# A change to a kernel

A Trainium2 kernel in raw Bass. Each change is traced through the code before it is run; then its result is given, and at the end why.

## The inputs

From the reference program:

~~~python
kernel_name = 'mk_prb_d2_jaxref_r8_67abf5'
~~~

The reference program's inputs, by name, type and shape:

~~~text
L0_attn_x_q: float32 [16, 256, 128]
L0_attn_w_q: float32 [16, 64, 128]
L0_attn_w_k: float32 [16, 64, 128]
L0_attn_w_v: float32 [16, 64, 128]
L0_attn_w_o: float32 [1024, 128]
L0_ffn_router_w: float32 [8, 128]
L0_ffn_w_gate: float32 [8, 128, 512]
L0_ffn_w_up: float32 [8, 128, 512]
L0_ffn_w_down: float32 [8, 512, 128]
L1_attn_Wq: float32 [128, 128]
L1_attn_Wk: float32 [128, 128]
L1_attn_Wv: float32 [256, 128]
L1_attn_Wg: float32 [256, 128]
L1_attn_Wo: float32 [128, 256]
L1_attn_gnorm_w: float32 [64]
L1_ffn_Wqkv: float32 [6, 128, 3072]
L1_ffn_q_scale: float32 [6, 64]
L1_ffn_k_scale: float32 [6, 64]
L1_ffn_Wo: float32 [6, 1024, 128]
L1_ffn_ln_g: float32 [6, 128]
L1_ffn_ln_b: float32 [6, 128]
L1_ffn_W1: float32 [6, 128, 682]
L1_ffn_b1: float32 [6, 682]
L1_ffn_W2: float32 [6, 341, 128]
L1_ffn_b2: float32 [6, 128]
~~~

## The kernel

This version passes the check below. Parts that the changes do not touch are left out, as marked.

~~~python
from contextlib import ExitStack
import numpy as np
import concourse.bass as bass
from concourse import mybir
F32 = mybir.dt.float32
BF16 = mybir.dt.bfloat16
ACT = mybir.ActivationFunctionType
ALU = mybir.AluOpType
AX = mybir.AxisListType
P = 128
SEQS, TOKENS, D = 16, 256, 128
BLOCKS = SEQS * TOKENS // P
BPS = TOKENS // P
LN_EPS = 1e-5
MASKED = -1e30
LN_EXP = "natural_log_exp_and_others"
CONSTS = {}
_at = 0
for _name, _n in (("ident", P), ("causal", 3 * P), ("rank", 256), ("ret_cos", 512), ("ret_sin", 512),
                  ("ret_decay", 4 * 3 * P), ("rotary", 512), ("band", 512), ("band_prev", 512)):
    CONSTS[_name] = (_at, _n)
    _at += _n
N_CONST = _at
def const_tables():
# ... lines 25 to 31 left out
    parts["rank"] = np.tile(8.0 - np.arange(8), (P, 32))
# ... lines 33 to 36 left out
class Memory:
    def __init__(self, nc, stack, phase):
        self.nc, self.stack, self.phase = nc, stack, phase
    def sb(self, name, shape, dt=F32):
        return self.stack.enter_context(self.nc.sbuf_tensor(f"{self.phase}_{name}", shape, dt))
    def banks(self):
        return [self.stack.enter_context(self.nc.psum_tensor(f"{self.phase}_bank{i}", [P, 512], F32)) for i in range(8)]
    def sem(self, name):
        return self.stack.enter_context(self.nc.semaphore(f"{self.phase}_{name}"))
# ... lines 46 to 62 left out
        def _(sp):
            if x_dram is not None:
                x_view = x_dram.rearrange("s (b p) f -> p (s b) f", p=P)
                for g in range(groups):
                    ks = slice(g * per, (g + 1) * per)
                    sp.dma_start(x1[:, ks, :], x_view[:, ks, :]).then_inc(x_in[g], 16)
                sp.dma_start(const[:, :], const_dram).then_inc(const_in, 16)
        @block.gpsimd
        def _(pool):
            if x_dram is not None:
                pool.memset(eps[:, :], LN_EPS).then_inc(eps_done, 1)
# ... lines 74 to 97 left out
        def _(pe):
            if x_dram is not None:
                pe.wait_ge(const_in, 16)
            ident = const[:, slice_of("ident")]
            for k in range(BLOCKS):
                pe.wait_ge(xn_done, k + 1)
                last = nc.tensor.transpose(bank[k // 4][:, k % 4 * P:(k % 4 + 1) * P], xn[:, k, :], ident)
                if k % 4 == 3:
                    last.then_inc(turned, 1)
        @block.scalar
        def _(act):
            if x_dram is not None:
                act.wait_ge(eps_done, 1)
            for g in range(groups):
                act.wait_ge(mv_done, g + 1)
                nc.scalar.activation(std[:, g * per:(g + 1) * per], mv[:, g * per:(g + 1) * per, 1],
                                     ACT.Sqrt, bias=eps[:, 0:1]).then_inc(std_done, 1)
            for q in range(8):
                act.wait_ge(turned, q + 1)
                nc.scalar.activation(xn_t[:, q * 512:(q + 1) * 512], bank[q][:, :], ACT.Copy).then_inc(copied, 1)
def slice_of(name):
    at, n = CONSTS[name]
    return slice(at, at + n)
A_HEADS, A_DIM = 16, 64
A_CHUNKS = A_HEADS // 2
A_WIDE = A_HEADS * A_DIM
def causal_attention(nc, wq_dram, wk_dram, wv_dram, wo_dram, x1, xn_t, ident_f, ident_b, causal_b,
                     for_later):
    with ExitStack() as stack:
# ... lines 127 to 151 left out
        H, C = A_HEADS, A_CHUNKS
        @block.sync
        def _(sp):
            for w, dram in ((wq, wq_dram), (wk, wk_dram), (wv, wv_dram)):
                sp.dma_start(w[:, :], dram).then_inc(w_in, 16)
            sp.dma_start(wo[:, :, :], wo_dram.rearrange("(c p) f -> p c f", p=P)).then_inc(w_in, 16)
            for i, (tile, dram) in enumerate(for_later):
                sp.dma_start(tile, dram).then_inc(later_in, 16)
            sp.wait_ge(later_in, 16 * len(for_later))
        @block.gpsimd
        def _(pool):
            nc.gpsimd.memset(q_even[A_DIM:P, :, :], 0.0).then_inc(zeros_done, 1)
            pool.wait_ge(zeros_done, 1)
            nc.gpsimd.memset(q_odd[0:A_DIM, :, :], 0.0).then_inc(zeros_done, 1)
            pool.wait_ge(zeros_done, 2)
            nc.gpsimd.tensor_copy(xs[:, :], xn_t[:, 0:TOKENS]).then_inc(xs_ready, 1)
            with pool.Fori(1, SEQS) as s:
                pool.wait_ge(v_psum, s * 4)
                nc.gpsimd.tensor_copy(xs[:, :], xn_t[:, bass.ds(s * TOKENS, TOKENS)]).then_inc(xs_ready, 1)
        @block.tensor
        def _(pe):
            def project_qk(n, c, first=False):
                if c >= 2:
                    pe.wait_ge(qk_act if c % 2 == 0 else qk_dve, n * (C // 2) + c // 2)
                elif not first:
                    pe.wait_ge(v_act if c % 2 == 0 else v_dve, n * 2)
                    pe.wait_ge(added, n * BPS)
                for i, w in enumerate((wq, wk)):
                    last = nc.tensor.matmul(proj_bank[c % 2][:, i * TOKENS:(i + 1) * TOKENS],
                                            w[:, c * P:(c + 1) * P], xs[:, :], start=True, stop=True)
                last.then_inc(qk_psum, 1)
            def project_v(n, u):
                if u < 2:
                    pe.wait_ge(qk_act if u == 0 else qk_dve, (n + 1) * (C // 2))
                else:
                    pe.wait_ge(v_act if u % 2 == 0 else v_dve, n * 2 + u // 2)
                last = nc.tensor.matmul(proj_bank[u % 2][:, :], xs[:, u // 2 * P:(u // 2 + 1) * P],
                                        wv[:, u % 2 * 512:(u % 2 + 1) * 512], start=True, stop=True)
                last.then_inc(v_psum, 1)
            def job(s, ahead):
                for t in range(H + 3):
                    if t < H:
                        c = t // 2
                        if t % 2 == 0:
                            pe.wait_ge(qk_act if c % 2 == 0 else qk_dve, s * (C // 2) + c // 2 + 1)
                        pe.wait_ge(exp_done, s * H + t)
                        sc, q = score_bank[t % 2], (q_even, q_odd)[t % 2]
# ... lines 199 to 250 left out
        def copy_qk(copy, c, done):
            src = proj_bank[c % 2]
            copy(q_even[0:A_DIM, c, :], src[0:A_DIM, 0:TOKENS], A_DIM ** -0.5)
            copy(q_odd[A_DIM:P, c, :], src[A_DIM:P, 0:TOKENS], A_DIM ** -0.5)
            copy(k_t[:, c, :], src[:, TOKENS:2 * TOKENS], 1.0).then_inc(done, 1)
        @block.scalar
        def _(act):
            def copy(out, src, scale):
                return nc.scalar.activation(out, src, ACT.Copy, scale=scale)
# ... lines 260 to 282 left out
            def copy_v(n):
                for u in (0, 2):
                    act.wait_ge(v_psum, n * 4 + u + 1)
                    nc.scalar.activation(v[:, u // 2, 0:512], proj_bank[0][:, :], ACT.Copy).then_inc(v_act, 1)
# ... lines 287 to 297 left out
            def copy(out, src, scale):
                return nc.vector.tensor_scalar(out, src, scale, None, ALU.mult)
# ... lines 300 to 331 left out
            def copy_v(n):
                for u in (1, 3):
                    dve.wait_ge(v_psum, n * 4 + u + 1)
                    nc.vector.tensor_copy(v[:, u // 2, 512:1024], proj_bank[1][:, :]).then_inc(v_dve, 1)
# ... lines 336 to 344 left out
EXPERTS, D_FF = 8, 512
FC = D_FF // P
def mixture_of_experts(nc, router_dram, x1, xn_t, const, wg, wu, wd):
    NB, E = BLOCKS, EXPERTS
    TC = 4
    CHUNKS = NB // TC
    with ExitStack() as stack:
# ... lines 352 to 365 left out
        ROUTE_STEPS = 16
        @block.sync
        def _(sp):
            sp.dma_start(rw[:, :], router_dram).then_inc(rw_in, 16)
        @block.gpsimd
        def _(pool):
            nc.gpsimd.tensor_copy(xs[:, :], xn_t[:, 0:TC * P]).then_inc(xs_ready, 1)
            with pool.Fori(1, CHUNKS) as n:
                pool.wait_ge(up_psum, n * E * FC)
                nc.gpsimd.tensor_copy(xs[:, :], xn_t[:, bass.ds(n * (TC * P), TC * P)]).then_inc(xs_ready, 1)
        @block.tensor
        def _(pe):
            def down(n, e):
                pe.wait_ge(hid_done, (n * E + e + 1) * FC)
                pe.wait_ge(added, (n * E + e - 1) * TC + 2 * TC)
                for b in range(TC):
                    for c in range(FC):
                        last = nc.tensor.matmul(down_bank[e % 2][:, b * P:(b + 1) * P], hid[:, e % 2, c, b * P:(b + 1) * P],
                                                wd[:, e, c, :], start=c == 0, stop=c == FC - 1)
                last.then_inc(down_psum, 1)
# ... lines 386 to 406 left out
        def _(act):
            act.wait_ge(route, 2)
            nc.scalar.activation(small["expo"][:, :, :], small["below"][:, :, :], ACT.Exp).then_inc(expo_done, 1)
            act.sem_inc(gate_done, 2)
            with act.Fori(0, CHUNKS) as n:
                for i in range(E * FC):
                    act.wait_ge(gate_psum, n * (E * FC) + i + 1)
                    if i >= 2:
                        act.wait_ge(hid_done, n * (E * FC) + i - 1)
                    nc.scalar.activation(gate[:, i % 2, :], gate_bank[i % 2][:, :], ACT.Silu).then_inc(gate_done, 1)
# ... lines 417 to 419 left out
            def over_experts(t):
                return t[:, :].unsqueeze(2).broadcast_to([P, NB, E])
# ... lines 422 to 457 left out
            def add_expert(n, e):
                dve.wait_ge(down_psum, n * E + e + 1)
                dve.wait_ge(added, (n * E + e) * TC + TC)
                for b in range(TC):
                    dst = x1[:, bass.ds(n * TC + b, 1), :].rearrange("p o f -> p (o f)")
                    w = s["weight"][:, bass.ds(n * TC + b, 1), e]
                    v.scalar_tensor_tensor(dst, down_bank[e % 2][:, b * P:(b + 1) * P], w, dst, ALU.mult, ALU.add).then_inc(added, 1)
# ... lines 465 to 477 left out
R_HEADS, R_DK, R_DV = 4, 32, 64
# ... lines 479 to 497 left out
def retention(nc, wqkv_dram, wg_dram, wo_dram, gnorm_dram, x1, xn_t, const, eps):
    V_WIDE = R_HEADS * R_DV
    with ExitStack() as stack:
# ... lines 501 to 534 left out
        NBH = BPS * R_HEADS
        @block.sync
        def _(sp):
            sp.dma_start(wqkv[:, :], wqkv_dram).then_inc(w_in, 16)
            sp.dma_start(wg[:, :], wg_dram).then_inc(w_in, 16)
            sp.dma_start(wo[:, :, :], wo_dram.rearrange("(c p) f -> p c f", p=P)).then_inc(w_in, 16)
            sp.dma_start(gnorm[:, :], gnorm_dram.partition_broadcast(P)).then_inc(w_in, 16)
        @block.gpsimd
        def _(pool):
            nc.gpsimd.memset(q_t[:, :, :], 0.0).then_inc(zeroed, 1)
            cos = const[:, slice_of("ret_cos")].rearrange("p (b n) -> p b n", b=BPS)
            def job(s):
                pool.wait_ge(qkv_psum, s * BPS + 1)
                nc.gpsimd.tensor_copy(xs[:, :], xn_t[:, bass.ds(s * TOKENS, TOKENS)]).then_inc(xs_ready, 1)
                pool.wait_ge(raw_ready, BPS * (s + 1))
                nc.gpsimd.tensor_tensor(part1[:, :, :], raw[:, :, :], cos, ALU.mult).then_inc(part1_done, 1)
            with pool.Fori(0, SEQS) as s:
                job(s)
# ... lines 553 to 634 left out
            def halves(t, which):
                return t.rearrange("p b (n two d) -> p two (b n) d", two=2, d=hd)[:, which]
# ... lines 637 to 666 left out
LAYERS, HEADS, DIM, WINDOW = 6, 16, 64, 32
PAIRS = HEADS // 2
HIDDEN = 341
H_ROWS = (128, 128, 85)
QK_SCALE = 8.0
VEC = {"ln_g": 0, "ln_b": 1, "b2": 2, "b_a": 3, "b_gate": 6}
N_VEC = 9
# ... lines 674 to 686 left out
def band_masks():
    i, j = np.arange(P)[:, None], np.arange(P)[None, :]
    own = np.where((j <= i) & (i - j <= WINDOW), 0.0, MASKED)
    before = np.where(i <= j[:, 0:WINDOW], 0.0, MASKED)
    return {"band": np.tile(own, (1, 4)), "band_prev": np.tile(before, (1, HEADS))}
def transformer(nc, t, y_t, const, ident_f, ident_b, eps):
    with ExitStack() as stack:
# ... lines 694 to 728 left out
        S = {n: m.sem(n) for n in (
# ... lines 730 to 738 left out
        K = 8
        def jobs(eng, body, ffn_alone, layer_start):
            with eng.Fori(0, LAYERS) as layer:
                layer_start(layer)
                body(layer, 0, layer * SEQS, False, True)
                with eng.Fori(1, SEQS - 1) as s:
                    body(layer, s, layer * SEQS + s, True, True)
                body(layer, SEQS - 1, layer * SEQS + SEQS - 1, True, False)
                ffn_alone(layer * SEQS + SEQS - 1)
        def plain_wait(eng):
            eng.wait_ge(S["zeroed"], 7)
        def units_of(slot, J):
            return 8 * J + 5 + slot, 1 if slot < 3 or slot == 7 else 0, (slot + 1) % 4
        def has_unit(slot, has_next):
            return 0 <= slot < (K if has_next else 3)
        def first_unit(u, J):
            return 8 * J + u, u // 4, u % 4
        def y_tokens(s, start, n):
            return y_t[:, bass.ds(s * TOKENS + start, n)]
# ... lines 758 to 776 left out
        def _(pool):
# ... lines 778 to 790 left out
            g.memset(ln_q[:, 1:2], float(8 * np.log(2.0))).then_inc(S["zeroed"], 1)
            pool.wait_ge(S["zeroed"], 7)
            h = D // 2
            def carry_wait():
                g.tensor_tensor(carrier[0:h, :], ones[0:h, 0:1], ones[0:h, 0:1], ALU.mult)
            def products_written(pairs, extra=0):
                pool.wait_ge(S["part1_done"], 2 * pairs + extra)
                pool.wait_ge(S["k_scaled"], pairs)
            def load_xs(s, J, b):
                pool.wait_ge(S["v_psum"], 4 * J + 2 * b + 1)
                carry_wait()
                g.tensor_copy(xs[0:h, b, :], y_t[0:h, bass.ds(s * TOKENS + b * P, P)]).then_inc(S["xs_ready"], 1)
                if b == 0:
                    g.tensor_copy(xs[h:D, 0, 1:P], y_t[h:D, bass.ds(s * TOKENS, P - 1)]).then_inc(S["xs_ready"], 1)
                else:
                    g.tensor_copy(xs[h:D, 1, :], y_t[h:D, bass.ds(s * TOKENS + P - 1, P)]).then_inc(S["xs_ready"], 1)
                pool.wait_ge(S["xs_ready"], 4 * J + 2 * b + 2)
            def unit(U, b, u):
                kind = u % 2
                pool.wait_ge(S["raw_ready"], U + 1)
                pool.wait_ge(S["rot_done"], U + 1)
                src = raw[:, u % 2, :].rearrange("p (n d) -> p n d", d=DIM)
                cos = table[:, b, 2 * kind, :].unsqueeze(1).broadcast_to([P, 8, DIM])
                g.tensor_tensor(part1[:, u % 2, :].rearrange("p (n d) -> p n d", d=DIM), src, cos, ALU.mult).then_inc(S["part1_done"], 1)
            def scale_k(U, b, u):
                pool.wait_ge(S["rot_done"], U + 3)
                pool.wait_ge(S["inv_norm_done"], U + 1)
                r = rot[:, u, :].rearrange("p (n d) -> p n d", d=DIM)
                g.tensor_tensor(r, r, norm2[:, b, u, :].unsqueeze(2).broadcast_to([P, 8, DIM]), ALU.mult).then_inc(S["k_scaled"], 1)
            def load_xf(s, J):
                pool.wait_ge(S["centred_done"], J + 1)
                pool.wait_ge(S["y_added"], J + 1)
                carry_wait()
                g.tensor_copy(xf[0:h, :], y_t[0:h, bass.ds(s * TOKENS, TOKENS)]).then_inc(S["xf_ready"], 1)
                g.tensor_copy(xf[h:D, 1:TOKENS], y_t[h:D, bass.ds(s * TOKENS, TOKENS - 1)]).then_inc(S["xf_ready"], 1)
                pool.wait_ge(S["xf_ready"], 2 * J + 2)
            def body(layer, s, J, has_ffn, has_next):
                for slot in range(K + 1):
                    if slot == 1 and has_ffn:
                        products_written(4 * J + 2, 2)
                        load_xf(s - 1, J - 1)
                    if slot == 2 and has_next:
                        products_written(4 * J + 3, 1)
                        load_xs(s + 1, J + 1, 0)
                    if has_unit(slot, has_next):
                        unit(*units_of(slot, J))
                    if slot % 2 and has_unit(slot - 1, has_next):
                        scale_k(*units_of(slot - 1, J))
                    if slot == 4 and has_next:
                        products_written(4 * J + 4, 2)
                        load_xs(s + 1, J + 1, 1)
            def layer_start(layer):
                J = layer * SEQS
                pool.wait_ge(S["ffn_added"], J + 1)
                load_xs(0, J, 0)
                load_xs(0, J, 1)
                pool.wait_ge(S["table_done"], layer + 2)
                for u in range(5):
                    unit(*first_unit(u, J))
                    if u in (2, 4):
                        scale_k(*first_unit(u - 1, J))
            def ffn_alone(F):
                products_written(4 * F + 4)
                load_xf(SEQS - 1, F)
            jobs(pool, body, ffn_alone, layer_start)
        @block.tensor
        def _(pe):
            mm = nc.tensor.matmul
            def unit_project(U, b, u, first=False):
                if not first:
                    pe.wait_ge(S["raw_ready"], U)
                half = u // 2
                at = (u % 2) * HEADS * DIM + half * 512
                mm(unit_bank[:, :], xs[:, b, :], wqkv[:, at:at + 512], start=True, stop=True).then_inc(S["unit_psum"], 1)
            def unit_turn(U, b, u, J_unit):
                if u % 2:
                    pe.wait_ge(S["k_scaled"], 4 * J_unit + 2 * b + u // 2 + 1)
                else:
                    pe.wait_ge(S["rot_done"], U + 3)
                if u % 2:
                    pe.wait_ge(S["q_even_sb"], 4 * J_unit + 2 * b + u // 2 + 2)
                    pe.wait_ge(S["q_odd_sb"], 4 * J_unit + 2 * b + u // 2 + 2)
                else:
                    pe.wait_ge(S["k_sb"], 4 * J_unit + 2 * b + u // 2 + 1)
                for i in range(4):
                    last = nc.tensor.transpose(q_turn_bank[:, i * P:(i + 1) * P], rot[:, u, i * P:(i + 1) * P], ident_f)
                last.then_inc(S["unit_turned"], 1)
            def v_project(J, u):
                b, half = u // 2, u % 2
                if u:
                    pe.wait_ge(S["v_sb"], 4 * J + u)
                at = 2 * HEADS * DIM + half * 512
                mm(v_bank[:, :], xs[:, b, :], wqkv[:, at:at + 512], start=True, stop=True).then_inc(S["v_psum"], 1)
            def scores(J, k):
                b, g4 = k // 4, k % 4
                if k % 2 == 0:
                    n = 4 * J + 2 * b + g4 // 2 + 1 + 1
                    pe.wait_ge(S["q_even_sb"], n)
                    pe.wait_ge(S["q_odd_sb"], n)
                    pe.wait_ge(S["k_sb"], n)
                pe.wait_ge(S["exp_done"], K * J + k - 1 + 2)
                sc = score_bank[k % 2]
                mm(sc[:, :], ident_b[:, :], band_b[:, :], start=True, stop=False)
                for i in range(4):
                    h = 4 * g4 + i
                    q = (q_even, q_odd)[h % 2]
                    tok = slice(b * P, (b + 1) * P)
                    last = mm(sc[:, i * P:(i + 1) * P], q[:, h // 2, tok], k_t[:, h // 2, tok], start=False, stop=i == 3)
                last.then_inc(S["scores_psum"], 1)
            def scores_before(J, has_ffn):
                for name in ("q_even_sb", "q_odd_sb"):
                    pe.wait_ge(S[name], 4 * J + 2 + 2 + 1)
                if has_ffn:
                    pe.wait_ge(S["ln_var_done"], J)
                else:
                    pe.wait_ge(S["ffn_added"], J + 1)
                mm(misc_bank[0:WINDOW, :], ident_b[:, 0:WINDOW], prev_b[:, :], start=True, stop=False)
                for h in range(HEADS):
                    q = (q_even, q_odd)[h % 2]
                    last = mm(misc_bank[0:WINDOW, h * WINDOW:(h + 1) * WINDOW], q[:, h // 2, P:P + WINDOW],
                              k_t[:, h // 2, P - WINDOW:P], start=False, stop=h == HEADS - 1)
                last.then_inc(S["prev_psum"], 1)
            def turn_probs(J, k):
                pe.wait_ge(S["probs_ready"], K * J + k + 1)
                pe.wait_ge(S["turned_sb"], K * J + k + 1)
                for i in range(4):
                    last = nc.tensor.transpose(p_turn_bank[:, i * P:(i + 1) * P], probs[:, k % 4, i, :], ident_f)
                last.then_inc(S["turned"], 1)
            def outputs(J, k):
                b, g4 = k // 4, k % 4
                if k % 2 == 0:
                    pe.wait_ge(S["o_sb"], 4 * J + k // 2 + 1)
                    pe.wait_ge(S["v_sb"], 4 * J + 2 * b + (k % 4) // 2 + 1)
                pe.wait_ge(S["turned_sb"], K * J + k + 2)
                if b:
                    pe.wait_ge(S["prev_turned"], 4 * J + k - 4 + 1)
                for i in range(4):
                    h = 4 * g4 + i
                    rows = slice(h % 2 * DIM, (h % 2 + 1) * DIM)
                    at = (h // 2 % 4) * P
                    hd = slice(h * DIM, (h + 1) * DIM)
                    last = mm(out_bank[rows, at:at + P], v[:, b, hd], probs_t[:, k % 2, i * P:(i + 1) * P], start=True, stop=b == 0)
                    if b:
                        last = mm(out_bank[rows, at:at + WINDOW], v[P - WINDOW:P, 0, hd],
                                  probs_prev_t[P - WINDOW:P, g4, i * WINDOW:(i + 1) * WINDOW], start=False, stop=True)
                last.then_inc(S["out_psum"], 1)
            def project_out(J):
                pe.wait_ge(S["o_sb"], 4 * J + 4 + 1)
                pe.wait_ge(S["ffn_added"], J + 1)
                for c in range(PAIRS):
                    last = mm(misc_bank[:, 0:TOKENS], wo[:, c, :], o_t[:, c, :], start=c == 0, stop=c == PAIRS - 1)
                last.then_inc(S["wo_psum"], 1)
            def ffn_mean(F):
                pe.wait_ge(S["xf_ready"], 2 * F + 2)
                mm(misc_bank[:, 0:TOKENS], ones[:, :], xf[:, :], start=True, stop=True).then_inc(S["mean_psum"], 1)
            def ffn_var(F):
                pe.wait_ge(S["sq_f_done"], F + 1)
                mm(misc_bank[:, 0:TOKENS], ones[:, :], sq_f[:, :], start=True, stop=True).then_inc(S["var_psum"], 1)
            def ffn_w1(F, c):
                rows = H_ROWS[c]
                if c == 0:
                    pe.wait_ge(S["xn_f_done"], F + 1)
                if c == 2:
                    pe.wait_ge(S["hid_done"], 3 * F + 1)
                for i in range(2):
                    at = i * HIDDEN + c * P
                    last = mm(w1_bank[c][0:rows, i * TOKENS:(i + 1) * TOKENS], w1[:, at:at + rows], xn_f[:, :], start=True, stop=True)
                last.then_inc(S["w1_psum"], 1)
            def ffn_w2(F):
                pe.wait_ge(S["hid_done"], 3 * F + 3)
                for c, rows in enumerate(H_ROWS):
                    last = mm(misc_bank[:, 0:TOKENS], w2[0:rows, c, :], hid[0:rows, c, :], start=c == 0, stop=c == 2)
                last.then_inc(S["w2_psum"], 1)
            def next_unit(k, J):
                if k in (3, 7):
                    pe.wait_ge(S["xs_ready"], 4 * J + (6 if k == 3 else 8))
                unit_project(*units_of(k, J))
            def body(layer, s, J, has_ffn, has_next):
                next_unit(0, J)
                for k in range(K + 3):
                    if k < K:
                        scores(J, k)
                    if k == 4:
                        scores_before(J, has_ffn)
                    if 2 <= k < K + 2:
                        turn_probs(J, k - 2)
                    if k == 3 and has_ffn:
                        ffn_var(J - 1)
                    if k < 4:
                        v_project(J, k)
                    if has_unit(k - 2, has_next):
                        U, b, u = units_of(k - 2, J)
                        unit_turn(U, b, u, J if k - 2 < 3 else J + 1)
                    if k == 0 and has_ffn:
                        project_out(J - 1)
                    if k == K and has_ffn:
                        pe.wait_ge(S["raw_ready"], 8 * J + (13 if has_next else 8))
                        ffn_w1(J - 1, 1)
                    if k == K + 2 and has_ffn:
                        ffn_w2(J - 1)
                    if k >= 3:
                        outputs(J, k - 3)
                    if k == K + 1 and has_ffn:
                        ffn_w1(J - 1, 2)
                    if has_unit(k + 1, has_next):
                        next_unit(k + 1, J)
                    if k == K - 1 and has_ffn:
                        pe.wait_ge(S["v_sb"], 4 * J + 4)
                        ffn_w1(J - 1, 0)
                    if k == 1 and has_ffn:
                        ffn_mean(J - 1)
            def layer_start(layer):
                J = layer * SEQS
                pe.wait_ge(S["wqkv_in"], 16 * (layer + 1))
                pe.wait_ge(S["xs_ready"], 4 * J + 4)
                for u in range(7):
                    if u < 5:
                        unit_project(*first_unit(u, J), first=u == 0)
                    if u >= 2:
                        unit_turn(*first_unit(u - 2, J), J)
                plain_wait(pe)
                pe.wait_ge(S["wo_in"], 16 * (layer + 1))
                pe.wait_ge(S["ffn_in"], 16 * 5 * (layer + 1))
            def ffn_alone(F):
                project_out(F)
                ffn_mean(F)
                ffn_var(F)
                for c in range(3):
                    ffn_w1(F, c)
                ffn_w2(F)
                plain_wait(pe)
                pe.wait_ge(S["ffn_added"], F + 2)
            pe.sem_inc(S["v_psum"], 3)
            pe.sem_inc(S["wo_psum"], 1)
            pe.wait_ge(S["const_done"], 2)
            pe.wait_ge(S["zeroed"], 7)
            jobs(pe, body, ffn_alone, layer_start)
        @block.scalar
        def _(act):
            a = nc.scalar.activation
            def unit_copy(U, b, u):
                act.wait_ge(S["unit_psum"], U + 1)
                act.wait_ge(S["rot_done"], U + 1)
                a(raw[:, u % 2, :], unit_bank[:, :], ACT.Copy)
                a(sq[:, u % 2, :], unit_bank[:, :], ACT.Square).then_inc(S["raw_ready"], 1)
            def unit_norm(U, b, u):
                act.wait_ge(S["norm2_done"], 2 * U + 2)
                a(ln_n[:, u % 2, :], norm2[:, b, u, :], ACT.Ln, scale=2.0 ** 16).then_inc(S["ln_n_done"], 1)
                act.wait_ge(S["ln_n_done"], U + 1)
                a(norm2[:, b, u, :], ln_n[:, u % 2, :], ACT.Exp, scale=-0.5, bias=ln_q[:, u % 2:u % 2 + 1]).then_inc(S["inv_norm_done"], 1)
            def unit_out(U, b, u):
                act.wait_ge(S["unit_turned"], U + 1 + 4)
                src = q_turn_bank[:, :].rearrange("p (c t) -> p c t", t=P)
                pairs, tok = slice(u // 2 * 4, u // 2 * 4 + 4), slice(b * P, (b + 1) * P)
                if u % 2:
                    a(k_t[:, pairs, tok], src, ACT.Copy).then_inc(S["k_sb"], 1)
                else:
                    a(q_even[0:DIM, pairs, tok], src[0:DIM], ACT.Copy).then_inc(S["q_even_sb"], 1)
            def v_copy(J, u):
                act.wait_ge(S["v_psum"], 4 * J + u + 1 + 3)
                b, half = u // 2, u % 2
                a(v[:, b, half * 512:(half + 1) * 512], v_bank[:, :], ACT.Copy).then_inc(S["v_sb"], 1)
            def exps(J, k):
                b, g4 = k // 4, k % 4
                act.wait_ge(S["neg_top_done"], K * J + k + 1)
                for i in range(4):
                    h = 4 * g4 + i
                    last = a(probs[:, k % 4, i, :], score_bank[k % 2][:, i * P:(i + 1) * P], ACT.Exp,
                             scale=norm2[:, b, h // 8 * 2, h % 8:h % 8 + 1], bias=neg_top[:, k, i:i + 1],
                             accum_out=sums[:, k, i:i + 1])
                last.then_inc(S["exp_done"], 1)
                if b:
                    act.wait_ge(S["arg_ready"], 4 * J + g4 + 1)
                    a(probs_prev[:, g4, :, :], arg_prev[:, g4, :, :], ACT.Exp).then_inc(S["exp_prev_done"], 1)
            def turned_copy(J, k):
                act.wait_ge(S["turned"], K * J + k + 1)
                a(probs_t[:, k % 2, :], p_turn_bank[:, :], ACT.Copy).then_inc(S["turned_sb"], 1)
            def ffn_square(F):
                act.wait_ge(S["centred_done"], F + 2)
                a(sq_f[:, :], centred[:, :], ACT.Square).then_inc(S["sq_f_done"], 1)
            def ffn_rstd(F):
                act.wait_ge(S["var_psum"], F + 1)
                a(ln_var[:, :], misc_bank[:, 0:TOKENS], ACT.Ln, bias=eps[:, 0:1]).then_inc(S["ln_var_done"], 1)
                act.wait_ge(S["ln_var_done"], F + 1)
                a(rstd_f[:, :], ln_var[:, :], ACT.Exp, scale=-0.5).then_inc(S["rstd_f_done"], 1)
            def ffn_gelu(F, c):
                rows = H_ROWS[c]
                act.wait_ge(S["w1_psum"], 3 * F + c + 1)
                a(gelu[0:rows, c, :], w1_bank[c][0:rows, TOKENS:2 * TOKENS], ACT.Gelu,
                  bias=vec[0:rows, VEC["b_gate"] + c:VEC["b_gate"] + c + 1]).then_inc(S["gelu_done"], 1)
            def body(layer, s, J, has_ffn, has_next):
                for k in range(K + 2):
                    if has_unit(k, has_next):
                        unit_copy(*units_of(k, J))
                    if k >= 2:
                        turned_copy(J, k - 2)
                    if has_unit(k - 1, has_next):
                        unit_norm(*units_of(k - 1, J))
                    if k < K:
                        exps(J, k)
                    if k < 4:
                        v_copy(J, k)
                    if k == 2 and has_ffn:
                        ffn_square(J - 1)
                    if k == 3 and has_ffn:
                        ffn_rstd(J - 1)
                    if has_unit(k - 2, has_next):
                        unit_out(*units_of(k - 2, J))
                    if k == K and has_ffn:
                        ffn_gelu(J - 1, 0)
                        ffn_gelu(J - 1, 1)
                    if k == K + 1 and has_ffn:
                        ffn_gelu(J - 1, 2)
                        nc.scalar.preload_act_table_set(LN_EXP)
            def layer_start(layer):
                J = layer * SEQS
                for u in range(7):
                    if u < 5:
                        unit_copy(*first_unit(u, J))
                    if 1 <= u <= 5:
                        unit_norm(*first_unit(u - 1, J))
                    if u >= 2:
                        unit_out(*first_unit(u - 2, J))
            def ffn_alone(F):
                ffn_square(F)
                ffn_rstd(F)
                for c in range(3):
                    ffn_gelu(F, c)
                nc.scalar.preload_act_table_set(LN_EXP)
            nc.scalar.preload_act_table_set(LN_EXP)
            act.sem_inc(S["exp_done"], 2)
            act.sem_inc(S["turned_sb"], 1)
            act.sem_inc(S["k_sb"], 1)
            act.sem_inc(S["q_even_sb"], 1)
            act.wait_ge(S["zeroed"], 7)
            jobs(act, body, ffn_alone, layer_start)
        @block.vector
        def _(dve):
            w = nc.vector
            hd = DIM // 2
            def unit_rotate(U, b, u):
                kind, slot = u % 2, u % 2
                dve.wait_ge(S["raw_ready"], U + 1)
                w.tensor_reduce(norm2[:, b, u, :], sq[:, slot, :].rearrange("p (n d) -> p n d", d=DIM), AX.X, ALU.add
                                ).then_inc(S["norm2_done"], 1)
                src = raw[:, slot, :].rearrange("p (n two d) -> p two n d", two=2, d=hd)
                dst = part2[:, slot, :].rearrange("p (n two d) -> p two n d", two=2, d=hd)
                for o in range(2):
                    sin = table[:, b, 2 * kind + 1, o * hd:(o + 1) * hd].unsqueeze(1).broadcast_to([P, 8, hd])
                    last = w.tensor_tensor(dst[:, o], src[:, 1 - o], sin, ALU.mult)
                last.then_inc(S["part2_done"], 1)
                dve.wait_ge(S["norm2_done"], 2 * U + 1)
                w.tensor_scalar(norm2[:, b, u, :], norm2[:, b, u, :], 1e-24, None, ALU.max).then_inc(S["norm2_done"], 1)
                dve.wait_ge(S["part2_done"], U + 1)
                dve.wait_ge(S["part1_done"], U + 1)
                dve.wait_ge(S["unit_turned"], U + 1)
                w.tensor_tensor(rot[:, u, :], part1[:, slot, :], part2[:, slot, :], ALU.add).then_inc(S["rot_done"], 1)
            def unit_out(U, b, u):
                if u % 2 == 0:
                    dve.wait_ge(S["unit_turned"], U + 1 + 4)
                    src = q_turn_bank[:, :].rearrange("p (c t) -> p c t", t=P)
                    w.tensor_copy(q_odd[DIM:P, u // 2 * 4:u // 2 * 4 + 4, b * P:(b + 1) * P], src[DIM:P]).then_inc(S["q_odd_sb"], 1)
            def maxima(J, k):
                b, g4 = k // 4, k % 4
                dve.wait_ge(S["scores_psum"], K * J + k + 1)
                last = w.tensor_reduce(top[:, k, :], score_bank[k % 2][:, :].rearrange("p (n j) -> p n j", j=P), AX.X, ALU.max)
                if b:
                    dve.wait_ge(S["prev_psum"], J + 1)
                    before = misc_bank[0:WINDOW, g4 * P:(g4 + 1) * P].rearrange("p (n j) -> p n j", j=WINDOW)
                    last = w.tensor_reduce(top_prev[:, g4, :], before, AX.X, ALU.max)
                last.then_inc(S["top_done"], 1)
                dve.wait_ge(S["top_done"], K * J + k + 1)
                if b:
                    w.tensor_tensor(top[0:WINDOW, k, :], top[0:WINDOW, k, :], top_prev[:, g4, :], ALU.max).then_inc(S["top_joined"], 1)
                    dve.wait_ge(S["top_joined"], 4 * J + g4 + 1)
                inv_q = norm2[:, b, g4 // 2 * 2, g4 % 2 * 4:g4 % 2 * 4 + 4]
                w.scalar_tensor_tensor(neg_top[:, k, :], top[:, k, :], -1.0, inv_q, ALU.mult, ALU.mult).then_inc(S["neg_top_done"], 1)
                if b:
                    w.tensor_tensor(arg_prev[:, g4, :, :], before, inv_q[0:WINDOW].unsqueeze(2).broadcast_to([WINDOW, 4, WINDOW]),
                                    ALU.mult).then_inc(S["arg_scaled"], 1)
                    dve.wait_ge(S["arg_scaled"], 4 * J + g4 + 1 + 1)
                    dve.wait_ge(S["neg_top_done"], K * J + k + 1)
                    w.tensor_tensor(arg_prev[:, g4, :, :], arg_prev[:, g4, :, :],
                                    neg_top[0:WINDOW, k, :].unsqueeze(2).broadcast_to([WINDOW, 4, WINDOW]), ALU.add).then_inc(S["arg_ready"], 1)
            def normalise_probs(J, k):
                b, g4 = k // 4, k % 4
                dve.wait_ge(S["exp_done"], K * J + k + 1 + 2)
                if b:
                    dve.wait_ge(S["exp_prev_done"], 4 * J + g4 + 1)
                    w.tensor_reduce(sum_prev[:, g4, :], probs_prev[:, g4, :, :], AX.X, ALU.add).then_inc(S["sum_prev_done"], 1)
                    dve.wait_ge(S["sum_prev_done"], 4 * J + g4 + 1)
                    w.tensor_tensor(sums[0:WINDOW, k, :], sums[0:WINDOW, k, :], sum_prev[:, g4, :], ALU.add).then_inc(S["sums_joined"], 1)
                    dve.wait_ge(S["sums_joined"], 4 * J + g4 + 1)
                w.reciprocal(inv[:, k, :], sums[:, k, :]).then_inc(S["inv_done"], 1)
                dve.wait_ge(S["inv_done"], K * J + k + 1)
                w.tensor_tensor(probs[:, k % 4, :, :], probs[:, k % 4, :, :], inv[:, k, :].unsqueeze(2).broadcast_to([P, 4, P]),
                                ALU.mult).then_inc(S["probs_ready"], 1)
                if b:
                    w.tensor_tensor(probs_prev[:, g4, :, :], probs_prev[:, g4, :, :],
                                    inv[0:WINDOW, k, :].unsqueeze(2).broadcast_to([WINDOW, 4, WINDOW]), ALU.mult).then_inc(S["prev_normed"], 1)
                    dve.wait_ge(S["prev_normed"], 4 * J + g4 + 1)
                    w.transpose(probs_prev_t[P - WINDOW:P, g4, :], probs_prev[:, g4, :, :].rearrange("p n j -> p (n j)")).then_inc(S["prev_turned"], 1)
            def out_copy(J, f):
                dve.wait_ge(S["out_psum"], K * J + 2 * f + 2)
                b, half = f // 2, f % 2
                w.tensor_copy(o_t[:, 4 * half:4 * half + 4, b * P:(b + 1) * P], out_bank[:, :].rearrange("p (c t) -> p c t", t=P)
                              ).then_inc(S["o_sb"], 1)
            def residual(s, J):
                dve.wait_ge(S["wo_psum"], J + 2)
                dst = y_tokens(s, 0, TOKENS)
                w.tensor_tensor(dst, misc_bank[:, 0:TOKENS], dst, ALU.add).then_inc(S["y_added"], 1)
            def ffn_centre(F):
                dve.wait_ge(S["mean_psum"], F + 1)
                w.tensor_tensor(centred[:, :], xf[:, :], misc_bank[:, 0:TOKENS], ALU.subtract).then_inc(S["centred_done"], 1)
            def ffn_norm(F):
                dve.wait_ge(S["rstd_f_done"], F + 1)
                w.scalar_tensor_tensor(scaled[:, :], centred[:, :], vec[:, VEC["ln_g"]:VEC["ln_g"] + 1], rstd_f[:, :],
                                       ALU.mult, ALU.mult).then_inc(S["scaled_done"], 1)
                dve.wait_ge(S["scaled_done"], F + 1)
                w.tensor_scalar(xn_f[:, :], scaled[:, :], vec[:, VEC["ln_b"]:VEC["ln_b"] + 1], None, ALU.add).then_inc(S["xn_f_done"], 1)
            def ffn_hidden(F, c):
                rows = H_ROWS[c]
                dve.wait_ge(S["gelu_done"], 3 * F + c + 1)
                w.scalar_tensor_tensor(hid[0:rows, c, :], w1_bank[c][0:rows, 0:TOKENS], vec[0:rows, VEC["b_a"] + c:VEC["b_a"] + c + 1],
                                       gelu[0:rows, c, :], ALU.add, ALU.mult).then_inc(S["hid_done"], 1)
            def ffn_add(s, F):
                dve.wait_ge(S["w2_psum"], F + 1)
                dst = y_tokens(s, 0, TOKENS)
                w.scalar_tensor_tensor(dst, misc_bank[:, 0:TOKENS], vec[:, VEC["b2"]:VEC["b2"] + 1], dst, ALU.add, ALU.add
                                       ).then_inc(S["ffn_added"], 1)
            def body(layer, s, J, has_ffn, has_next):
                for k in range(K + 3):
                    if k < K:
                        maxima(J, k)
                    if 1 <= k <= K:
                        normalise_probs(J, k - 1)
                    if k == 0 and has_ffn:
                        residual(s - 1, J - 1)
                    if k == 2 and has_ffn:
                        ffn_centre(J - 1)
                    if has_unit(k, has_next):
                        unit_rotate(*units_of(k, J))
                    if has_unit(k - 2, has_next):
                        unit_out(*units_of(k - 2, J))
                    if k == 4 and has_ffn:
                        ffn_norm(J - 1)
                    if k == K and has_ffn:
                        ffn_hidden(J - 1, 0)
                        ffn_hidden(J - 1, 1)
                    if k == K + 1 and has_ffn:
                        ffn_hidden(J - 1, 2)
                    if k == K + 2 and has_ffn:
                        ffn_add(s - 1, J - 1)
                    if k >= 4 and k % 2 == 0:
                        out_copy(J, (k - 4) // 2)
            def layer_start(layer):
                J = layer * SEQS
                dve.wait_ge(S["scales_in"], 16 * (layer + 1))
                for b in range(BPS):
                    base = const[:, slice_of("rotary")].rearrange("p (b n) -> p b n", b=BPS)[:, b, :]
                    last = w.tensor_tensor(table[:, b, :, :].rearrange("p a d -> p (a d)"), base, qk_scales[:, :], ALU.mult)
                last.then_inc(S["table_done"], 1)
                dve.wait_ge(S["table_done"], layer + 2)
                for u in range(7):
                    if u < 5:
                        unit_rotate(*first_unit(u, J))
                    if u >= 2:
                        unit_out(*first_unit(u - 2, J))
                dve.wait_ge(S["ffn_in"], 16 * 5 * (layer + 1))
            def ffn_alone(F):
                residual(SEQS - 1, F)
                ffn_centre(F)
                ffn_norm(F)
                for c in range(3):
                    ffn_hidden(F, c)
                ffn_add(SEQS - 1, F)
            w.tensor_copy(band_b[:, :], const[:, slice_of("band")]).then_inc(S["const_done"], 1)
            w.tensor_copy(prev_b[:, :], const[:, slice_of("band_prev")]).then_inc(S["const_done"], 1)
            for name, n in (("rot_done", 2), ("unit_turned", 4), ("q_odd_sb", 1), ("o_sb", 1), ("table_done", 1),
                            ("ffn_added", 1), ("centred_done", 1), ("arg_scaled", 1)):
                dve.sem_inc(S[name], n)
            dve.wait_ge(S["zeroed"], 7)
            jobs(dve, body, ffn_alone, layer_start)
def add_transposed(nc, x1, y_t, ident):
    with ExitStack() as stack:
        m = Memory(nc, stack, "last")
        bank = m.banks()
        turned, added = m.sem("turned"), m.sem("added")
        block = stack.enter_context(nc.Block())
        @block.tensor
        def _(pe):
            for k in range(BLOCKS):
                last = nc.tensor.transpose(bank[k // 4][:, k % 4 * P:(k % 4 + 1) * P], y_t[:, k * P:(k + 1) * P], ident)
                if k % 4 == 3:
                    last.then_inc(turned, 1)
        @block.vector
        def _(dve):
            for q in range(8):
                dve.wait_ge(turned, q + 1)
                dst = x1[:, 4 * q:4 * q + 4, :]
                nc.vector.tensor_tensor(dst, bank[q][:, :].rearrange("p (k f) -> p k f", f=D), dst, ALU.add).then_inc(added, 1)
def store_output(nc, x1, out_dram):
    with ExitStack() as stack:
        m = Memory(nc, stack, "store")
        stored = m.sem("stored")
        block = stack.enter_context(nc.Block())
        view = out_dram.rearrange("s (b p) f -> p (s b) f", p=P)
        @block.sync
        def _(sp):
            sp.dma_start(view, x1[:, :, :]).then_inc(stored, 16)
            sp.wait_ge(stored, 16)
def program(nc, t, out):
    with ExitStack() as stack:
        m = Memory(nc, stack, "main")
        x1 = m.sb("x1", [P, BLOCKS, D])
        xn_t = m.sb("xn_t", [P, SEQS * TOKENS])
        const = m.sb("const", [P, N_CONST])
        eps = m.sb("eps", [P, 1])
        ident_b = m.sb("ident_b", [P, P], BF16)
        ident_f = const[:, slice_of("ident")]
        with ExitStack() as first_layer:
            f = Memory(nc, first_layer, "layer0")
            causal_b = f.sb("causal_b", [P, 3 * P], BF16)
            wg, wu = (f.sb(n, [P, EXPERTS, D_FF]) for n in ("wg", "wu"))
            wd = f.sb("wd", [P, EXPERTS, FC, D])
            normalise(nc, "norm0", x1, xn_t, const, eps, t["x"], t["const"], ((ident_b, "ident"), (causal_b, "causal")))
            causal_attention(nc, t["wq"], t["wk"], t["wv"], t["wo"], x1, xn_t, ident_f, ident_b, causal_b,
                             ((wg[:, :, :], t["moe_gate"].rearrange("e p n -> p e n")), (wu[:, :, :], t["moe_up"].rearrange("e p n -> p e n")),
                              (wd[:, :, :, :], t["moe_down"].rearrange("e (c p) n -> p e c n", p=P))))
            mixture_of_experts(nc, t["router"], x1, xn_t, const, wg, wu, wd)
        normalise(nc, "norm1", x1, xn_t, const, eps)
        retention(nc, t["ret_qkv"], t["ret_g"], t["ret_o"], t["ret_gnorm"], x1, xn_t, const, eps)
        transformer(nc, t, xn_t, const, ident_f, ident_b, eps)
        add_transposed(nc, x1, xn_t, ident_f)
        store_output(nc, x1, out)
def kernel(**inputs):
    import concourse.bacc as bacc
    from concourse.bass_utils import run_bass_kernel_spmd
    a = {n: np.asarray(v) for n, v in inputs.items()}
    def proj(w):
        return w.reshape(-1, D).T
    b1 = np.zeros((LAYERS, 2, 3 * P), np.float32)
    b1[:, :, 0:HIDDEN] = a["L1_ffn_b1"].reshape(LAYERS, 2, HIDDEN)
    vectors = np.concatenate([a["L1_ffn_ln_g"][:, None], a["L1_ffn_ln_b"][:, None], a["L1_ffn_b2"][:, None],
                              b1.reshape(LAYERS, 6, P)], 1).transpose(0, 2, 1)
    scales = np.concatenate([f(a[n]) for n in ("L1_ffn_q_scale", "L1_ffn_k_scale")
                             for f in (lambda w: w, lambda w: np.roll(w, DIM // 2, 1))], 1)
    arrays = {
        "tr_qkv": a["L1_ffn_Wqkv"], "tr_o": a["L1_ffn_Wo"], "tr_w1": a["L1_ffn_W1"], "tr_w2": a["L1_ffn_W2"],
        "tr_vec": vectors, "tr_scales": scales,
        "x": a["L0_attn_x_q"],
        "const": const_tables(),
        "router": a["L0_ffn_router_w"].T, "moe_gate": a["L0_ffn_w_gate"], "moe_up": a["L0_ffn_w_up"], "moe_down": a["L0_ffn_w_down"],
        "ret_qkv": np.concatenate([a["L1_attn_Wq"].T, a["L1_attn_Wk"].T, a["L1_attn_Wv"].T], 1),
        "ret_g": a["L1_attn_Wg"].T, "ret_o": a["L1_attn_Wo"].T, "ret_gnorm": a["L1_attn_gnorm_w"],
        "wq": proj(a["L0_attn_w_q"]), "wk": proj(a["L0_attn_w_k"]), "wv": proj(a["L0_attn_w_v"]), "wo": a["L0_attn_w_o"],
    }
    arrays = {"in_" + n: np.ascontiguousarray(v) for n, v in arrays.items()}
    nc = bacc.Bacc("TRN2", target_bir_lowering=False, num_devices=1)
    t = {n[3:]: nc.dram_tensor(n, list(v.shape), F32, kind="ExternalInput").ap() for n, v in arrays.items()}
    out = nc.dram_tensor("result", [SEQS, TOKENS, D], F32, kind="ExternalOutput").ap()
    program(nc, t, out)
    r = run_bass_kernel_spmd(nc, [arrays], core_ids=[0])
    return r.results[0]["result"]
~~~

## The check

Each version is built for the chip and then run in the instruction-level simulator with its race detector on. The run must end, and the outputs must be finite and agree with the reference within bounds. A version can fail by a data race, a semaphore race, a deadlock, NaN or inf, wrong values, a read of memory that it has not written, or a refusal by the build. The simulator fills memory that was never written with NaN and refuses most reads of bytes that still belong to an earlier tile. The race detector takes semaphore waits and drains, with what follows from them, as order. Queue order serves between TensorE's matmuls and transposes, except in the row-tile case below; on another engine it does not order a compute instruction's write after an earlier compute instruction's read, whatever the distance. It also counts as data races, when nothing orders them, two engines on one PSUM bank and 32-partition quadrant, reads included; two matmuls from different row tiles of one tiling mode into one bank and quadrant; and two Pool instructions in which different Q7 cores both read or both write the same 16 partitions, the cores being counted from each operand's start partition. A wait on an engine's compute instruction covers its earlier compute instructions. Most reads of SBUF or PSUM bytes last written under another tensor's name are refused, padding included.

## Change 1, to the kernel above

~~~diff
--- before.py
+++ after.py
@@ -978,9 +978,6 @@
                         ffn_var(J - 1)
                     if k < 4:
                         v_project(J, k)
-                    if has_unit(k - 2, has_next):
-                        U, b, u = units_of(k - 2, J)
-                        unit_turn(U, b, u, J if k - 2 < 3 else J + 1)
                     if k == 0 and has_ffn:
                         project_out(J - 1)
                     if k == K and has_ffn:
@@ -994,6 +991,9 @@
                         ffn_w1(J - 1, 2)
                     if has_unit(k + 1, has_next):
                         next_unit(k + 1, J)
+                    if has_unit(k - 2, has_next):
+                        U, b, u = units_of(k - 2, J)
+                        unit_turn(U, b, u, J if k - 2 < 3 else J + 1)
                     if k == K - 1 and has_ffn:
                         pe.wait_ge(S["v_sb"], 4 * J + 4)
                         ffn_w1(J - 1, 0)
@@ -1079,10 +1079,12 @@
                 a(gelu[0:rows, c, :], w1_bank[c][0:rows, TOKENS:2 * TOKENS], ACT.Gelu,
                   bias=vec[0:rows, VEC["b_gate"] + c:VEC["b_gate"] + c + 1]).then_inc(S["gelu_done"], 1)
             def body(layer, s, J, has_ffn, has_next):
-                for k in range(K + 2):
+                for k in range(K + 3):
                     if has_unit(k, has_next):
                         unit_copy(*units_of(k, J))
-                    if k >= 2:
+                    if has_unit(k - 3, has_next):
+                        unit_out(*units_of(k - 3, J))
+                    if 2 <= k < K + 2:
                         turned_copy(J, k - 2)
                     if has_unit(k - 1, has_next):
                         unit_norm(*units_of(k - 1, J))
@@ -1094,8 +1096,6 @@
                         ffn_square(J - 1)
                     if k == 3 and has_ffn:
                         ffn_rstd(J - 1)
-                    if has_unit(k - 2, has_next):
-                        unit_out(*units_of(k - 2, J))
                     if k == K and has_ffn:
                         ffn_gelu(J - 1, 0)
                         ffn_gelu(J - 1, 1)
@@ -1228,10 +1228,10 @@
                         residual(s - 1, J - 1)
                     if k == 2 and has_ffn:
                         ffn_centre(J - 1)
+                    if has_unit(k - 3, has_next):
+                        unit_out(*units_of(k - 3, J))
                     if has_unit(k, has_next):
                         unit_rotate(*units_of(k, J))
-                    if has_unit(k - 2, has_next):
-                        unit_out(*units_of(k - 2, J))
                     if k == 4 and has_ffn:
                         ffn_norm(J - 1)
                     if k == K and has_ffn:
~~~

### Trace

1. The hunks, in order.
 - PE `body`: `unit_turn(k-2)` moves from after `v_project` to after `next_unit(k+1)`, so behind `outputs`. Touches `q_turn_bank`, `rot`, `unit_turned`.
 - ACT `body`: the range grows to K+3; `unit_out` goes from slot k-2 to slot k-3 and runs before `turned_copy`, which is now bounded by `2 <= k < K + 2`. Touches `k_t`, `q_even`, `k_sb`, `q_even_sb`.
 - ACT `body`: the old `unit_out(k-2)` goes.
 - DVE `body`: `unit_out` goes from slot k-2 after `unit_rotate` to slot k-3 before it. Touches `q_odd`, `q_odd_sb`.

2. Slot map. `units_of(slot, J)` gives U=8J+5+slot. Slot 0 is (b1,u1), slot 1 (b1,u2), slot 2 (b1,u3), slot 3 (b0,u0), 4 (b0,u1), 5 (b0,u2), 6 (b0,u3), 7 (b1,u0). With `has_next`, all eight are used, so turns fall at PE k=2..9 and outs at k=3..10. The ACT range of 11 trips and the DVE range of 11 trips both reach k=10, so no out is dropped. Without `has_next`, slots 0..2 come out at k=3..5.

3. ACT at k=10. Only `has_unit(7)` holds; `turned_copy`, `unit_norm` and `exps` are all guarded off. The `ACT.Copy` follows `preload_act_table_set(LN_EXP)`; the Trainium skill (ScalarE: Activation LUTs) says copy is filler in every set. Closed.

4. Is `q_turn_bank` still protected? A turn of slot j waits for the outs of slot j-1: odd u waits on `q_even_sb` and `q_odd_sb`, even u on `k_sb`. For slot 1 (u2, b1, J=0), PE k=3 waits `k_sb` >= 3, while initial 1 plus two from `layer_start` plus slot 0 gives 4. The printed threshold is 4·0+2·1+1+1 = 4, correcting the 3 just written. Slot 0's out is at ACT k=3, after the slot 0 turn at PE k=2. That order is attainable, and the bank is held by semaphores.

5. Does ACT reach its k=3 out? `unit_copy(slot 3)` waits for `unit_psum` from `next_unit(3)` at PE k=2, now ahead of the slot 0 turn, and for `rot_done` >= U+1 = 9: initial 2 plus seven rotations, through slot 1. Both are available. `unit_out(slot 0)` then waits `unit_turned` >= 5+1+4 = 10: initial 4, five from `layer_start`, one from slot 0. Met.

6. Do the scores get their operands? `scores(0,4)` needs n = 0+2+0+2 = 4 on three semaphores. `q_even_sb` and `q_odd_sb`: initial 1 plus first units u=0, 2 and 4, whose inner u is 0, 2, 0, gives 4. `k_sb`: 1+2+slot 0 = 4. All are met by the k=3 outs, so `scores_psum` reaches 5.

7. Next on PE at k=4 is `scores_before(0, False)`. It loops over `q_even_sb` and `q_odd_sb` with `pe.wait_ge(S[name], 4 * J + 2 + 2 + 1)`, hence 5. The fifth count is slot 1, the first even unit in the body. For ACT, slot 1 now goes out at k=4 behind only `unit_copy(slot 4)`, whose projection was issued at PE k=3, so `q_even_sb` reaches 5.

8. Who gives `q_odd_sb` its fifth count? Only DVE's `unit_out`. DVE k=3 now runs `unit_out(slot 0)`, u=1, where `if u % 2 == 0` fails and nothing is incremented. Slot 1 comes at DVE k=4, which starts with `maxima(J, 4)`. There b = 4//4 = 1, so after `scores_psum` >= 5 it runs `dve.wait_ge(S["prev_psum"], J + 1)`, hence 1. The increment of `prev_psum` is `last.then_inc(S["prev_psum"], 1)` at the end of `scores_before`, behind PE's wait for `q_odd_sb` >= 5.
 The circle: DVE holds at `prev_psum` >= 1 with `q_odd_sb` at 4; PE holds at `q_odd_sb` >= 5 with `prev_psum` at 0. Before the change slot 1's out was at DVE k=3, ahead of `maxima(4)`.

9. Could another increment break the circle? The only extra on `q_odd_sb` is the initial `dve.sem_inc` of 1, already counted. `prev_psum` is absent from the printed `sem_inc` lists. Each queue takes its waits in program order, so neither side can get past. This is layer 0, s=0, J=0, on every schedule.

10. Is a race met earlier? Up to there, `rot` is kept by `unit_rotate`'s `unit_turned` wait. The outs write tokens of b=1, while scores 0..3 read b=0. `outputs` uses `out_bank`, separate by name from `q_turn_bank`; the bank assignment is left out, but neither bank changes. Later trips, where outs for J+1 write b=0 tokens, are never reached.

11. Forecast: the certain fault is the cycle between PE `scores_before(0)` and DVE `maxima(0, 4)` at k=4 of the first body. No race or bad value is found ahead of it, so the run should stop in a deadlock.

Verdict before the run: it deadlocks (chance of passing: 2 in 100).

### Result

The version deadlocked.

~~~text
DeadlockException: Deadlock detected!
simulate(): machine quiescent with 8 timeline(s) still parked — deadlock:
  Core 0: PE waits for DVE, DVE waits for PE.
  The program has branches, so an instruction said to be still to come may never run.
  Core 0: PE is stuck at I-4083 (RegisterAlu, just before kernel.py:907): tr_q_odd_sb (Sem205) is 4 and must be >= 5. DVE I-5899 (TensorCopy, kernel.py:1152) adds 1 on each pass of its loop, and DVE is stuck in that loop at I-6034; 11 more instructions would add to it.
  Core 0: DVE is stuck at I-6034 (TensorReduce, kernel.py:1160): tr_prev_psum (Sem209) is 0 and must be >= 1. PE I-4101 (Matmult, kernel.py:910) would add 1, but comes 17 instructions after I-4083, where PE is stuck; 2 more instructions would add to it.
  Core 0: PL is stuck at I-3638 (EventSemaphore, just before kernel.py:814): tr_raw_ready (Sem195) is 10 and must be >= 11. ACT I-5041 (Activation, kernel.py:1035) adds 1 on each pass of its loop, and ACT is stuck in that loop at I-5219; 23 more instructions would add to it.
  Core 0: ACT is stuck at I-5219 (Activation, kernel.py:1067): tr_turned (Sem224) is 2 and must be >= 3. PE I-4021 (Matmult, kernel.py:917) adds 1 on each pass of its loop, and PE is stuck in that loop at I-4083; 23 more instructions would add to it.
  Core 0: SP is stuck at I-7031 (FusedRegOps, just before kernel.py:762): tr_v_psum (Sem207) is 7 and must be >= 67. PE I-3992 (Matmult, kerne
~~~

## Trying a fix

Step 8 found it: PE, `tr_q_odd_sb` 4 of 5, and DVE, `tr_prev_psum` 0 of 1, await each other. DVE's `unit_out(k-3)` must precede `maxima(J, k)`, keeping PE's late turn and the k-3 slot. ACT's out already stands early; the message's tail is cut.

~~~diff
--- before.py
+++ after.py
@@ -1221,4 +1221,6 @@
             def body(layer, s, J, has_ffn, has_next):
                 for k in range(K + 3):
+                    if has_unit(k - 3, has_next):
+                        unit_out(*units_of(k - 3, J))
                     if k < K:
                         maxima(J, k)
@@ -1229,6 +1231,4 @@
                     if k == 2 and has_ffn:
                         ffn_centre(J - 1)
-                    if has_unit(k - 3, has_next):
-                        unit_out(*units_of(k - 3, J))
                     if has_unit(k, has_next):
                         unit_rotate(*units_of(k, J))
~~~

At DVE k=4 the slot 1 copy waits only for PE's turn at k=3, then gives `q_odd_sb` its fifth count before `maxima(4)`. In general DVE k needs the turn of PE k-1, which needs outs of ACT or DVE k-1, so no circle appears. `q_turn_bank` keeps its waits, and each copy into `q_odd` follows a turn queued behind the scores that read it. The remaining risk is a race in later trips through the left-out bank assignment. Chance of passing: 88 in 100.

The patched version passed the check.

The pass confirms that the circle between PE and DVE is gone and that no race shows in later trips; the patched version was not run on a chip. The patch cures the fault by order alone and keeps PE's late turn and the k-3 slot. It gives up the change's place for the DVE out behind `maxima(J, k)`. That order puts `maxima(J, k)` behind nothing new on PE: it already waits for `scores(J, k)`, which PE issues after its turn at k-1. The printed code shows no further place to mend.

## Why change 1 failed

The deciding rule comes from the code: each engine's stream meets its waits in program order, so a count must not stand behind a wait that its consumer satisfies only after it has received that count. In the passing kernel slot 1's out ran at DVE k=3, before `maxima(J, 4)`. The Trainium skill (Debugging Trainium Hangs) lists unsatisfiable semaphore waits as a cause of hangs, so a chip would hang too (not run).

The trace in hindsight. Step 8 decided it, with step 7 giving the PE half; both hold. The wrong 3 in step 4 was corrected there to 4, and the recount gives 0+2+1+1 = 4. Step 7's claim that ACT brings `q_even_sb` to 5 fits the message, which has ACT parked later, at `turned` >= 3. Step 9's question about another increment is settled by the value 4 in the message. Step 10 left the bank assignment unread, but the verdict did not rest on it; the patched version keeps the ACT and PE moves, and its pass leaves no race reported from them.

To carry over. When an instruction that supplies a count is moved later on one engine, count the semaphore at the other engine's waits for it, and check that the supplying instruction does not now stand behind a wait for a result that the other engine gives only after its own wait.
